# A change to a kernel

A Trainium2 kernel in raw Bass. Each change is traced through the code before it is run; then its result is given, and at the end why.

## The inputs

From the reference program:

~~~python
kernel_name = 'mk_adj_ffn_d2_adj_r2_4f2064'
~~~

The reference program's inputs, by name, type and shape:

~~~text
x: float32 [2048, 512]
adj: float32 [2048, 2048]
L0_gnn_W_seq: float32 [512, 512]
L0_gnn_a1: float32 [32]
L0_gnn_a2: float32 [32]
L0_gnn_W_out: float32 [512, 512]
L0_gnn_b_out: float32 [512]
L0_ffn_gate_w: float32 [512, 8]
L0_ffn_w_gate: float32 [8, 512, 384]
L0_ffn_w_up: float32 [8, 512, 384]
L0_ffn_w_down: float32 [8, 384, 512]
L1_ffn_Wr: float32 [512, 8]
L1_ffn_br: float32 [8]
L1_ffn_W1: float32 [8, 512, 2048]
L1_ffn_b1: float32 [8, 2048]
L1_ffn_W2: float32 [8, 2048, 512]
L1_ffn_b2: float32 [8, 512]
~~~

## The kernel

This version passes the check below. Parts that the changes do not touch are left out, as marked.

~~~python
from contextlib import ExitStack
import concourse.bass as bass
from concourse import mybir
F32 = mybir.dt.float32
F32R = mybir.dt.float32r
BF16 = mybir.dt.bfloat16
U32 = mybir.dt.uint32
I32 = mybir.dt.int32
ALU = mybir.AluOpType
ACT = mybir.ActivationFunctionType
AX = mybir.AxisListType
RMAX = bass.bass_isa.ReduceOp.max
P = 128
N = 2048
D = 512
NT = N // P
KD = D // P
H = 16
DH = D // H
E = 8
TOPK = 2
# ... lines 22 to 29 left out
EPS = 1e-5
# ... lines 31 to 35 left out
def rounds(eng, total, period, step, tail=2):
# ... lines 37 to 43 left out
class Chain:
    def __init__(self, eng, sem, passed=None):
        self.eng, self.sem, self.n, self.off, self.passed = eng, sem, 0, 0, passed
    def link(self, ins):
        self.n += 1
        ins.then_inc(self.sem, 1)
        self.hold()
    def hold(self):
        self.eng.wait_ge(self.sem, self.off + self.n)
        if self.passed is not None:
            self.eng.sem_inc(self.passed, 1)
    def loop(self, i, per_round):
        self.off = i * per_round
# ... lines 57 to 64 left out
    def sb(self, name, shape, dt=F32):
        return self.stack.enter_context(self.nc.sbuf_tensor(f"{self.tag}_{name}", shape, dt))
    def ps(self, name, shape, dt=F32):
        return self.stack.enter_context(self.nc.psum_tensor(f"{self.tag}_{name}", shape, dt))
    def sem(self, name):
        s = self.nc.alloc_semaphore(f"{self.tag}_{name}")
        SPENT.append(s)
        return s
def constants(nc, k):
    with ExitStack() as st:
        c = Ctx(nc, st, "const")
        filled, shaped = c.sem("filled"), c.sem("shaped")
        with nc.Block() as block:
            @block.gpsimd
            def _(pool):
# ... lines 80 to 89 left out
                pool.iota(k.expert_id[:], pattern=[[1, E]], base=0, channel_multiplier=0,
                          allow_small_or_imprecise_dtypes=True).then_inc(shaped, 1)
                pool.iota(k.block_start[:], pattern=[[BR, N // BR]], base=0, channel_multiplier=0,
                          allow_small_or_imprecise_dtypes=True).then_inc(shaped, 1)
                pool.iota(k.block_id[:], pattern=[[1, NB0]], base=0, channel_multiplier=0,
# ... lines 95 to 107 stand in the diff
            @block.vector
            def _(dve):
                ch = Chain(dve, ch_s)
                for n in range(NT):
                    dve.bn_aggr(mv[:, n, :], bn[:, n, :]).then_inc(ch_s, 1)
                ch.n = NT
                dve.wait_ge(ch_s, NT)
# ... lines 115 to 125 stand in the diff
                act.activation(root[:], var[:], ACT.Sqrt).then_inc(root_ready, 1)
def project_heads(nc, k, x_sb, mean, rstd, w_hi, w_lo, seq, s1, s2, adjT, adjT_dram, isolated, iso_row):
    with ExitStack() as st:
        c = Ctx(nc, st, "proj")
        FILL = 4
        xn = c.sb("xn", [P, 2, D])
# ... lines 132 to 145 left out
        with nc.Block() as block:
            @block.sync
            def _(sp):
                def spill(q):
                    sp.dma_start(adjT_dram[512 * q:512 * q + 512, :].rearrange("(t p) n -> p t n", p=P),
                                 adjT[:, 4 * q:4 * q + 4, :]).then_inc(spilled[q], 16)
                spill(3)
                sp.wait_ge(iso_kept, 1)
                sp.dma_start(iso_row.rearrange("a (t p) -> (a t) p", p=P), isoT[:]).then_inc(iso_wrote, 16)
                sp.wait_ge(iso_wrote, 16)
                sp.dma_start(iso[:], iso_row.to_broadcast([P, N])).then_inc(iso_in, 16)
                for q in range(3):
                    spill(q)
                for q in range(4):
                    sp.wait_ge(spilled[q], 16)
            @block.gpsimd
            def _(pool):
                pool.wait_ge(iso_cast, 1)
                for t in range(NT - FILL):
                    if t % 4 == 0:
                        pool.wait_ge(spilled[t // 4], 16)
                    pool.tensor_tensor(adjT[:, t, :], adjT[:, t, :], isob[:], ALU.add).then_inc(filled_p, 1)
            @block.scalar
            def _(act):
# ... lines 170 to 174 left out
                def step(t, u, at, left):
# ... lines 176 to 178 left out
                    act.copy(seq[:, t, :], out[u][:]).then_inc(copied, 1)
# ... lines 180 to 185 left out
            def _(dve):
# ... lines 187 to 189 left out
                def norm(t, u):
                    dve.tensor_scalar(xn[:, u, :], x_sb[:, t, :], mean[:, bass.ds(t, 1)], rstd[:, bass.ds(t, 1)],
                                      ALU.subtract, ALU.mult).then_inc(normed, 1)
# ... lines 193 to 195 left out
                def step(t, v, at, left):
# ... lines 197 to 205 left out
                    if v == 3:
# ... lines 207 to 209 left out
                        dve.tensor_tensor(a_t, a_t, isob[:], ALU.add).then_inc(filled_v, 1)
# ... lines 211 to 242 left out
def transpose_adj(nc, k, adj, adjT, isolated, rowsum, colsum, x, x_sb, bn, W_seq, a1, a2, w, w_hi, w_lo):
    with ExitStack() as st:
# ... lines 245 to 251 left out
        prod = c.sb("prod", [P, KD, H, DH])
        x_in = [c.sem(f"x_in{q}") for q in range(4)]
        cast, turned, kept, ended, stats = (c.sem(x) for x in ("cast", "turned", "kept", "ended", "stats"))
        w_in, halved, w_full, w_high, w_split = (c.sem(x) for x in ("w_in", "halved", "w_full", "w_high", "w_split"))
        passed = c.sem("passed")
        with nc.Block() as block:
            @block.sync
            def _(sp):
                for u in range(2):
                    sp.dma_start(a[:, u, :], adj[u * P:(u + 1) * P, :]).then_inc(loaded[u], 16)
                sp.dma_start(w[:, :, 0:D], W_seq.rearrange("(k p) n -> p k n", p=P)).then_inc(w_in, 16)
                sp.dma_start(a_rows[:, 0, :], a1.rearrange("(a d) -> a d", a=1).to_broadcast([P, DH])).then_inc(w_in, 16)
                sp.dma_start(a_rows[:, 1, :], a2.rearrange("(a d) -> a d", a=1).to_broadcast([P, DH])).then_inc(w_in, 16)
                with sp.Fori(1, NT // 2) as i:
                    for u in range(2):
                        sp.wait_ge(cast, 2 * i + u - 1)
                        sp.sem_inc(passed, 1)
                        sp.dma_start(a[:, u, :], adj[bass.ds((2 * i + u) * P, P), :]).then_inc(loaded[u], 16)
                for q in range(4):
                    sp.dma_start(x_sb[:, 4 * q:4 * q + 4, :],
                                 x[512 * q:512 * q + 512, :].rearrange("(t p) d -> p t d", p=P)).then_inc(x_in[q], 16)
            @block.gpsimd
            def _(pool):
                pool.wait_ge(w_in, 48)
                ch = Chain(pool, halved)
                for m in range(2):
                    for j in range(KD):
                        ch.link(pool.tensor_tensor(prod[:, j], w[:, j, 0:D].rearrange("p (h d) -> p h d", d=DH),
                                                   a_rows[:, m:m + 1, :].to_broadcast([P, H, DH]), ALU.mult))
                    width = DH // 2
                    while width > 1:
                        ch.link(pool.tensor_tensor(prod[:, :, :, 0:width], prod[:, :, :, 0:width],
                                                   prod[:, :, :, width:2 * width], ALU.add))
                        width //= 2
                    ch.link(pool.tensor_tensor(w[:, :, D + m * H:D + (m + 1) * H], prod[:, :, :, 0], prod[:, :, :, 1], ALU.add))
                pool.sem_inc(w_full, 1)
            @block.scalar
            def _(act):
                def cast_rows(t, u, fills):
                    act.wait_ge(loaded[u], 16 * fills)
                    act.wait_ge(turned, START + t - 1)
                    act.activation(ab[:, u, :], a[:, u, :], ACT.Copy, accum_out=rowsum[:, bass.ds(t, 1)]).then_inc(cast, 1)
                def step(t, u, at, left):
                    if left > 1:
                        cast_rows(t + 1, (u + 1) % 2, at(2) + (u + 1) // 2 + 1)
                act.wait_ge(loaded[0], 16)
                act.activation(ab[:, 0, :], a[:, 0, :], ACT.Copy, accum_out=rowsum[:, 0:1]).then_inc(cast, 1)
                rounds(act, NT, 2, step)
                act.wait_ge(w_full, 1)
                act.copy(w_hi[:], w[:]).then_inc(w_high, 1)
            @block.vector
            def _(dve):
                dve.sem_inc(kept, START)
                def step(t, u, at, left):
                    dve.wait_ge(turned, START + t + 1)
                    dve.tensor_copy(adjT[:, :, bass.ds(t * P, P)], turned_ps[u][:]).then_inc(kept, 1)
# ... lines 308 to 314 left out
                for n in range(NT):
                    if n % 4 == 0:
                        dve.wait_ge(x_in[n // 4], 16)
                    dve.bn_stats(bn[:, n, :], x_sb[:, n, :]).then_inc(stats, 1)
            @block.tensor
            def _(pe):
                pe.sem_inc(turned, START)
                def step(t, u, at, left):
                    pe.wait_ge(cast, t + 1)
                    pe.wait_ge(kept, START + t - 1)
                    for j in range(NT):
                        pe.transpose(turned_ps[u][:, j, :], ab[:, u, j * P:(j + 1) * P], k.identb[:])
                    for j in range(NT):
                        mm = pe.matmul(col_ps[:, j:j + 1], ab[:, u, j * P:(j + 1) * P], k.ones[:, 0:1], start=False,
                                       stop=False, skip_group_check=True)
                    mm.then_inc(turned, 1)
                pe.matmul(col_ps[:], k.zerob[:], k.zerob[:, 0:NT], start=True, stop=False, skip_group_check=True)
                rounds(pe, NT, 2, step)
def softmax_factors(nc, k, s1, s2, ea, eb, g, ns2, big_s2, s1_rows, rowsum, colsum, dinv):
    with ExitStack() as st:
# ... lines 335 to 340 left out
        deg, some, root, t = (c.sb(n, [P, NT]) for n in ("deg", "some", "root", "t"))
        s1T_ps = c.ps("s1T_ps", [H, NT, P])
        topped, maxed, difs, turned, kept, wrote = (c.sem(x) for x in ("topped", "maxed", "difs", "turned", "kept", "wrote"))
        ch_s, exps, deg_ready, rooted = c.sem("chain"), c.sem("exps"), c.sem("deg_ready"), c.sem("rooted")
        with nc.Block() as block:
            @block.vector
            def _(dve):
                dve.tensor_reduce(top[:], s2[:].rearrange("p t h -> p h t"), AX.X, ALU.max).then_inc(topped, 1)
                dve.tensor_scalar(ns2[:], s2[:], -1.0, None, ALU.mult).then_inc(ch_s, 1)
                dve.tensor_scalar(big_s2[:], s2[:], BIG, None, ALU.mult).then_inc(ch_s, 1)
# ... lines 351 to 353 left out
                ch = Chain(dve, ch_s)
                ch.n = 2
                dve.wait_ge(ch_s, 2)
                ch.link(dve.tensor_tensor(pos[:], s1[:], mrow, ALU.add))
                dve.tensor_scalar(pos[:], pos[:], 0.0, None, ALU.max).then_inc(difs, 1)
                dve.wait_ge(turned, 1)
                dve.tensor_copy(s1T[:], s1T_ps[:].rearrange("h t p -> h (t p)")).then_inc(kept, 1)
                ch.link(dve.tensor_tensor(deg[:], rowsum[:], colsum[:], ALU.add))
                ch.link(dve.tensor_scalar(deg[:], deg[:], 0.5, 1.0, ALU.mult, ALU.add))
# ... lines 363 to 373 stand in the diff
                pool.wait_ge(topped, 1)
                pool.partition_all_reduce(m[:], top[:], P, RMAX).then_inc(maxed, 1)
            @block.scalar
            def _(act):
                act.wait_ge(difs, 1)
                act.activation(ea[:], dif[:], ACT.Exp).then_inc(exps, 1)
                act.activation(eb[:], dif[:], ACT.Exp, scale=SLOPE).then_inc(exps, 1)
                act.wait_ge(difs, 2)
                act.activation(g[:], pos[:], ACT.Exp, scale=-(1.0 - SLOPE)).then_inc(exps, 1)
                act.wait_ge(deg_ready, 1)
                act.activation(root[:], deg[:], ACT.Sqrt).then_inc(rooted, 1)
            @block.tensor
            def _(pe):
                for n in range(NT):
                    mm = pe.transpose(s1T_ps[:, n, :], s1[:, n, :], k.ident[:])
                mm.then_inc(turned, 1)
            @block.sync
            def _(sp):
                sp.wait_ge(kept, 1)
                sp.dma_start(s1_rows, s1T[:]).then_inc(wrote, 16)
                sp.wait_ge(wrote, 16)
def attention(nc, k, adjT, seq, ea, eb, g, ns2, big_s2, s1_rows, tables):
    HB = NT // 2
    HW = N // 2
# ... lines 398 to 401 left out
    with ExitStack() as st:
# ... lines 403 to 421 left out
        def prepare(ch, h, b):
            v = vals[:].rearrange("p t (w c) -> p t w c", w=2)
            for w, e in ((0, ea), (1, eb)):
                f = e[:, :, bass.ds(h, 1)]
                ch.eng.tensor_tensor(v[:, :, w, 0:DH], seq[:, :, bass.ds(h * DH, DH)],
                                     f.to_broadcast([P, NT, DH]), ALU.mult).then_inc(ch.sem, 1)
                ch.eng.tensor_copy(v[:, :, w, DH:C1], f).then_inc(ch.sem, 1)
# ... lines 429 to 437 left out
        with nc.Block() as block:
            @block.sync
            def _(sp):
# ... lines 441 to 446 left out
                with sp.Fori(1, H // 2) as i:
                    for u in range(2):
# ... lines 449 to 452 left out
                        sp.dma_start(s1_row[:, u, :], s1_rows[bass.ds(2 * i + u, 1), :].to_broadcast([P, N])).then_inc(rows_in[u], 16)
                sp.wait_ge(cleared, 16 * len(tables))
            @block.scalar
            def _(act):
                with act.Fori(0, H // 2) as i:
                    for v in range(4):
                        u, half, n, h = v // 2, v % 2, 4 * i + v, 2 * i + v // 2
                        act.wait_ge(rows_in[u], 16 * (i + 1))
                        for j in range(NT):
                            if j not in STEPPED:
                                continue
                            src = s1_row[:, u, half * HW:(half + 1) * HW]
# ... lines 465 to 471 left out
            def _(pool):
                ch = Chain(pool, ch_p, passed_p)
                pool.wait_ge(parts_ready, 1)
                def head(h, u):
                    pool.wait_ge(mask_used, NT + 2 * NT * h)
                    pool.sem_inc(passed_p, 1)
                    prepare(ch, h + 1, 1 - u)
                    pool.sem_inc(parts_ready, 1)
                with pool.Fori(0, H // 2 - 1) as i:
                    ch.loop(i, 2 * LINKS)
                    head(2 * i, 0)
                    head(2 * i + 1, 1)
                assert ch.n == 2 * LINKS
                ch.off = (H // 2 - 2) * 2 * LINKS
                head(H - 2, 0)
            @block.vector
            def _(dve):
                ch = Chain(dve, ch_v)
                def masks(i, v, js):
# ... lines 491 to 493 left out
                    for j in js:
                        dve.wait_ge(mask_used, n * NT + j + 1)
                        at = adjT[:, j, half * HW:(half + 1) * HW]
                        if j not in STEPPED:
                            dve.scalar_tensor_tensor(out=mask[:, j, :], in0=s1_row[:, u, half * HW:(half + 1) * HW],
                                                     scalar=ns2[:, j, bass.ds(h, 1)], in1=at, op0=ALU.is_gt,
                                                     op1=ALU.mult).then_inc(masked, 1)
                        else:
                            q = STEPPED.index(j)
                            dve.wait_ge(stepped, n * len(STEPPED) + q + 1)
                            dve.tensor_tensor(mask[:, j, :], step[:, q % RD, :], at, ALU.mult).then_inc(masked, 1)
                def combine(i, v):
                    half, n, h = v % 2, 4 * i + v, 2 * i + v // 2
                    dve.wait_ge(mask_used, NT + (n + 1) * NT)
                    dve.tensor_reduce(sums[:], acc[v % 2][:, :, 0:6 * C1].rearrange("p b (s c) -> p b c s", s=3),
                                      AX.X, ALU.add).then_inc(acc_free, 1)
# ... lines 510 to 557 left out
    k.before = c.sb("before", [P, P], BF16)
# ... lines 559 to 565 left out
def project_out(nc, k, hid, x_dram, W_out, b_out, x_sb, bn):
    with ExitStack() as st:
# ... lines 568 to 581 left out
        passed, stats = c.sem("passed"), c.sem("stats")
        turned, high, low, summed = c.sem("turned"), c.sem("high"), c.sem("low"), c.sem("summed")
        staged, biased, negated, exped, added = c.sem("staged"), c.sem("biased"), c.sem("negated"), c.sem("exped"), c.sem("added")
        with nc.Block() as block:
            @block.sync
            def _(sp):
                sp.dma_start(w[:], W_out.rearrange("(k p) n -> p k n", p=P)).then_inc(loaded, 16)
                sp.dma_start(bias[:], b_out.rearrange("(a d) -> a d", a=1).to_broadcast([P, D])).then_inc(loaded, 16)
                for q in range(4):
                    sp.dma_start(x_sb[:, 4 * q:4 * q + 4, :],
                                 x_dram[512 * q:512 * q + 512, :].rearrange("(t p) d -> p t d", p=P)).then_inc(x_in, 16)
            @block.gpsimd
            def _(pool):
                def step(t, u, at, left):
                    pool.wait_ge(turned, START + t - 1)
                    pool.sem_inc(passed, 1)
                    pool.tensor_copy(tile[:, u, :], hid[:, t, :]).then_inc(staged, 1)
                for t in range(2):
                    pool.tensor_copy(tile[:, t, :], hid[:, t, :]).then_inc(staged, 1)
                with pool.Fori(1, NT // 2) as i:
                    for u in range(2):
                        step(2 * i + u, u, None, None)
# ... lines 604 to 675 left out
def route(nc, k, tag, x_sb, mean, rstd, W_r, b_r, xn, put_at, get_from, weight, block_expert, table=None, spill=None):
    capped = block_expert is None
    GROUPS = [slice(0, 2), slice(2, 4)] + [slice(n, n + 4) for n in range(4, NT, 4)]
    NG = len(GROUPS)
    G = max(g.stop - g.start for g in GROUPS)
    group_of = [g for g, tiles in enumerate(GROUPS) for _ in range(tiles.start, tiles.stop)]
    with ExitStack() as st:
# ... lines 683 to 712 left out
        loaded, stored, normed, turned, copied, scored, score_kept, backed = (
            c.sem(x) for x in ("loaded", "stored", "normed", "turned", "copied", "scored", "score_kept", "backed"))
        chosen_s, ranked, placed, put, gapped, exped, ch_s = (
# ... lines 716 to 718 left out
        with nc.Block() as block:
            @block.sync
            def _(sp):
                sp.dma_start(w[:], W_r.rearrange("(k p) e -> p k e", p=P)).then_inc(loaded, 16)
                if b_r is not None:
                    sp.dma_start(bias[:], b_r.rearrange("(a d) -> a d", a=1).to_broadcast([P, E])).then_inc(loaded, 16)
                if spill is not None:
                    for q in range(4):
                        sp.dma_start(spill[512 * q:512 * q + 512, :].rearrange("(t p) d -> p t d", p=P),
                                     x_sb[:, 4 * q:4 * q + 4, :]).then_inc(stored, 16)
                    sp.wait_ge(stored, 64)
            if capped:
                @block.gpsimd
                def _(pool):
                    for g in range(NG):
                        pool.wait_ge(placed, g + 1)
                        dispatch(pool, xn, put_at, table, put, members(g))
                    pool.wait_ge(put, SENT)
# ... lines 737 to 753 left out
            def _(pe):
# ... lines 755 to 769 left out
                def rank(g):
                    pe.wait_ge(chosen_s, g + 1)
                    tiles = GROUPS[g]
                    pe.matmul(rank_ps[:, tiles, :], k.before[:], sel[:, tiles, :], start=True, stop=True)
                    pe.matmul(total_ps[:, tiles, :], k.ones[:], sel[:, tiles, :], start=True, stop=True).then_inc(ranked, 1)
# ... lines 775 to 779 left out
                pe.wait_ge(loaded, 16 if b_r is None else 32)
# ... lines 781 to 785 left out
            def _(dve):
                for n in range(NT):
                    dve.tensor_scalar(xn[:, n, :], x_sb[:, n, :], mean[:, n:n + 1], rstd[:, n:n + 1],
                                      ALU.subtract, ALU.mult).then_inc(normed, 1)
# ... lines 790 to 797 left out
                def choose(g):
                    tiles = GROUPS[g]
# ... lines 800 to 804 left out
                    for n in members(g):
                        dve.max(best[:, n, :], logits[:, n, :]).then_inc(ch_s, 1)
                    ch.n += len(members(g))
                    ch.hold()
                    for n in members(g):
                        dve.max_index(best_id[:, n, :], best[:, n, :], logits[:, n, :]).then_inc(ch_s, 1)
# ... lines 811 to 813 left out
                    for q in range(TOPK):
                        dve.tensor_tensor(hot[q][:, tiles, :], spread(k.expert_id[:], len(members(g))),
                                          chosen[:, tiles, q:q + 1].to_broadcast([P, len(members(g)), E]), ALU.is_equal).then_inc(ch_s, 1)
                    ch.n += TOPK
                    ch.hold()
                    dve.tensor_tensor(sel[:, tiles, :], hot[0][:, tiles, :], hot[1][:, tiles, :], ALU.add).then_inc(chosen_s, 1)
                def rank(g):
                    tiles = GROUPS[g]
# ... lines 822 to 825 left out
                def pick(out, values, tiles):
                    for q in range(TOPK):
                        dve.tensor_tensor(t[q][:, tiles, :], hot[q][:, tiles, :], values[:, tiles, :], ALU.mult).then_inc(ch_s, 1)
                    ch.n += TOPK
                    ch.hold()
                    for q in range(TOPK):
                        dve.tensor_reduce(out[:, q, tiles], t[q][:, tiles, :], AX.X, ALU.add).then_inc(ch_s, 1)
                    ch.n += TOPK
                    ch.hold()
                def place(tiles):
# ... lines 836 to 841 left out
                    if not capped:
                        dve.tensor_copy(get_from[:, :, tiles], slot[:, :, tiles]).then_inc(placed, 1)
                        dve.tensor_copy(put_at[:, :, tiles], slot[:, :, tiles]).then_inc(placed, 1)
# ... lines 845 to 847 left out
                    ch.link(dve.tensor_tensor(far[:, :, tiles], far[:, :, tiles], slot[:, :, tiles], ALU.add))
                    dve.tensor_copy(put_at[:, :, tiles], far[:, :, tiles]).then_inc(placed, 1)
                    ch.link(dve.tensor_copy(get_from[:, :, tiles], slot[:, :, tiles]))
# ... lines 851 to 856 left out
                if not capped:
                    ch.link(dve.tensor_tensor(cmp[:], before_tile[:, NT:NT + 1, :].rearrange("p a e -> p e a").to_broadcast([P, E, N // BR]),
                                              k.block_start[:].rearrange("p (a t) -> p a t", a=1).to_broadcast([P, E, N // BR]), ALU.is_gt))
                    ch.link(dve.tensor_reduce(blocks[:], cmp[:], AX.X, ALU.add))
                    ch.link(dve.memset(ends[:, 0:1], 0.0))
                    for e in range(E):
                        ch.link(dve.tensor_tensor(ends[:, e + 1:e + 2], ends[:, e:e + 1], blocks[:, e:e + 1], ALU.add))
                    ch.link(dve.tensor_tensor(cmpb[:], spread(ends[:, 1:E + 1], NB0),
                                              k.block_id[:].rearrange("p (b a) -> p b a", a=1).to_broadcast([P, NB0, E]), ALU.is_le))
                    ch.link(dve.tensor_reduce(blk[:], cmpb[:], AX.X, ALU.add))
                    ch.link(dve.tensor_scalar(block_expert[:], blk[:], float(E - 1), None, ALU.min))
                    ch.link(dve.tensor_scalar(ends[:], ends[:], float(BR), None, ALU.mult))
                    place(slice(0, NT))
                dve.wait_ge(exped, 1)
                ch.link(dve.tensor_scalar(gap[:], tail[:], 1.0, None, ALU.add))
                ch.link(dve.reciprocal(weight[:, 0, :], gap[:]))
                ch.link(dve.tensor_tensor(weight[:, 1, :], weight[:, 0, :], tail[:], ALU.mult))
                if capped:
                    ch.link(dve.tensor_tensor(weight[:], weight[:], kept[:], ALU.mult))
def dispatch(pool, xn, put_at, table, put, tiles):
    for n in tiles:
        for q in range(TOPK):
# ... lines 879 to 920 stand in the diff
    with ExitStack() as st:
        c = Ctx(nc, st, "moe0")
        x, y = xn[:, 0:4, :], xn[:, 4:6, :]
        put = c.sem("put")
# ... lines 925 to 940 left out
        stored = [c.sem(f"stored{u}") for u in range(2)]
# ... lines 942 to 948 left out
        with nc.Block() as block:
            @block.sync
            def _(sp):
                sp.sem_inc(stored[0], 16)
                sp.sem_inc(stored[1], 16)
                def load_rows(p, r):
                    sp.dma_start(x[:, 2 * r:2 * r + 2, :], table[bass.ds(p * BR, BR), :].rearrange("(s q) d -> q s d", q=P)).then_inc(x_in[r], 16)
                def load_weights(p, r):
                    ex = sp.value_load(block_expert[0:1, bass.ds(p, 1)], min_val=0, max_val=E - 1)
                    for dst, src in zip(raws[r], (w_gate, w_up, w_down)):
                        sp.dma_start(dst[:], src[bass.ds(ex, 1), :, :].rearrange("a (k q) i -> q (a k) i", q=P)).then_inc(w_in[r], 16)
                def store(b, u):
                    sp.wait_ge(evac, b + 1)
                    sp.sem_inc(passed_s, 1)
                    sp.dma_start(returned[bass.ds(b * P, P), :], y[:, u, :]).then_inc(stored[u], 16)
# ... lines 964 to 984 left out
                for u in range(2):
                    sp.wait_ge(stored[u], 16 * (NB0 + 1))
            @block.gpsimd
            def _(pool):
                dispatch(pool, xn, put_at, table, put, range(NT))
                pool.wait_ge(put, SENT)
# ... lines 991 to 1054 left out
            def _(dve):
# ... lines 1056 to 1061 left out
                def gate_up(b, v):
                    dve.wait_ge(gated, b + 1)
                    dve.tensor_tensor(h[v % 2][:], sg[:, v % 2, :], u_ps[v % 2][:, 0:I0], ALU.mult).then_inc(hidden, 1)
# ... lines 1065 to 1070 left out
                def step(b, v, at, left):
# ... lines 1072 to 1077 left out
                    dve.wait_ge(stored[u], 16 * (at(2) + v // 2 + 1))
# ... lines 1079 to 1083 left out
                for n in range(3):
                    split_w(0, 0, n)
                split_x(0, 0)
                gate_up(0, 0)
                split_x(1, 1)
# ... lines 1089 to 1098 stand in the diff
        at = c.sb("at", [P, R, HW], BF16)
        s = [c.sb(f"s{r}", [P, HW], F32R) for r in range(R)]
        acc = [c.ps(f"acc{b}", [P, D]) for b in range(HB)]
# ... lines 1102 to 1113 stand in the diff
                for half in range(2):
                    for j in range(NT):
                        if half or j >= R:
# ... lines 1117 to 1132 stand in the diff
                    if j >= R:
                        dve.wait_ge(low, j - R + 1)
                        dve.wait_ge(kept, j - R + 1)
                    dve.tensor_scalar(z_tile(j), src[:, j, :], mean[:, j:j + 1], z_scale[:, j:j + 1],
                                      ALU.subtract, ALU.mult).then_inc(made, 1)
                def finish(half):
# ... lines 1139 to 1185 stand in the diff
            def _(pe):
                pe.sem_inc(used, R)
                pe.sem_inc(read, HB)
                with pe.Fori(0, 2) as half:
                    for j in range(NT):
                        pe.wait_ge(built, half * NT + j + 1)
                        pe.wait_ge(low, j + 1)
                        for b in range(HB):
# ... lines 1194 to 1196 left out
                            pe.matmul(acc[b][:], lhs, z_hi[:, j, :], start=(j == 0), stop=False)
                            mm = pe.matmul(acc[b][:], lhs, z_lo[:, j, :], start=False, stop=(j == NT - 1))
# ... lines 1199 to 1204 left out
def experts_mlp(nc, k, x_sb, table, W1, b1, W2, b2, returned, x_from):
    MC = D // P
    NC = HID // 512
    R = 4
    with ExitStack() as st:
# ... lines 1210 to 1230 left out
        up, act_done, h_high, h_low, down, y_done, stored = (
            c.sem(n) for n in ("up", "act_done", "h_high", "h_low", "down", "y_done", "stored"))
        passed_s, passed_p = c.sem("passed_sp"), c.sem("passed_pool")
        x_back = c.sem("x_back")
        with nc.Block() as block:
            @block.sync
            def _(sp):
                sp.sem_inc(stored, 16)
                sp.dma_start(b1_rows[:], b1.rearrange("e (m p) -> (e m) p", p=P)).then_inc(b1_in, 16)
                def chunk(e, n):
                    src = W1[bass.ds(e, 1), :, n * 512:(n + 1) * 512] if n < NC else \
                        W2[bass.ds(e, 1), (n - NC) * 512:(n - NC + 1) * 512, :]
                    sp.dma_start(raw[:, n % R], src.rearrange("a (k p) i -> p (a k) i", p=P)).then_inc(raw_in[n % R], 16)
                def store(e):
                    sp.wait_ge(y_done, START + CT * (e + 1))
                    sp.sem_inc(passed_s, 1)
                    sp.dma_start(returned[bass.ds(e * CAP, CAP), :].rearrange("(s p) d -> p s d", p=P), y[:]).then_inc(stored, 16)
                def rows(e):
                    sp.dma_start(x[:], table[bass.ds(e * CAP, CAP), :].rearrange("(s p) d -> p s d", p=P)).then_inc(x_in, 16)
# ... lines 1250 to 1272 left out
                sp.wait_ge(stored, 16 * (E + 1))
                sp.wait_ge(x_back, 64)
            @block.tensor
            def _(pe):
# ... lines 1277 to 1309 left out
                def expert(e, last):
# ... lines 1311 to 1313 left out
                    for n in range(NC):
                        down_chunk(e, n)
                        if n == 1 and not last:
# ... lines 1317 to 1322 left out
            def _(act):
# ... lines 1324 to 1332 left out
                def x_parts(e):
                    for j in range(KD):
                        act.wait_ge(turned, KD * e + j + 1)
                        act.copy(x_hi[:, j, :], xT_ps[j % 2][:]).then_inc(x_high, 1)
                def gelus(e, n):
                    for m in range(MC):
                        g = (HID // P) * e + n * MC + m
                        act.wait_ge(up, g + 1)
                        act.wait_ge(h_low, START + (HID // P) * e + max(n * MC + m - 1, 0))
                        act.activation(hf[:, m % 2, :], h_ps[m % 2][:], ACT.Gelu,
                                       bias=b1_col[:, bass.ds(e, 1), n * MC + m]).then_inc(act_done, 1)
# ... lines 1344 to 1351 stand in the diff
                        w_part(e, n + 2)
                    for n in range(NC):
                        if n == 1 and not last:
                            x_parts(e + 1)
                        if n < NC - 2:
                            w_part(e, NC + n + 2)
                        elif not last:
# ... lines 1359 to 1363 left out
            def _(dve):
# ... lines 1365 to 1369 left out
                def x_parts(e):
                    for j in range(KD):
                        dve.wait_ge(x_high, KD * e + j + 1)
                        dve.tensor_tensor(x_lo[:, j, :], xT_ps[j % 2][:], x_hi[:, j, :], ALU.subtract).then_inc(x_low, 1)
# ... lines 1374 to 1376 left out
                        dve.tensor_tensor(h_lo[n * MC + m][:], hf[:, m % 2, :], h_hi[n * MC + m][:], ALU.subtract).then_inc(h_low, 1)
                def finish(e):
                    dve.wait_ge(down, NC * (e + 1))
                    dve.wait_ge(b2_in, 16 * (e + 1))
                    dve.wait_ge(stored, 16 * e + 16)
# ... lines 1382 to 1389 stand in the diff
                        w_part(e, n + 2)
                    for n in range(NC):
                        if n == 1 and not last:
                            x_parts(e + 1)
                        if n < NC - 2:
                            w_part(e, NC + n + 2)
                        elif not last:
# ... lines 1397 to 1402 left out
            def _(pool):
                with pool.Fori(0, E) as e:
                    pool.wait_ge(y_done, START + CT * e + 0)
                    pool.sem_inc(passed_p, 1)
                    pool.dma_start(b2_row[:], b2[bass.ds(e, 1), :].to_broadcast([P, D])).then_inc(b2_in, 16)
def graph_moe_kernel(nc, x, adj, W_seq, a1, a2, W_out, b_out, gate_w, w_gate, w_up, w_down, Wr, br, W1, b1, W2, b2, out):
    rows0, rows1 = NB0 * BR, E * CAP
    def scratch(name, shape):
        return nc.dram_tensor(name, shape, F32, kind="Internal").ap()
    s1_rows, iso_row = scratch("s1_rows", [H, N]), scratch("iso_row", [1, N])
    sent0, back0 = scratch("sent0", [rows0, D]), scratch("back0", [rows0, D])
    sent1, back1 = scratch("sent1", [rows1, D]), scratch("back1", [rows1, D])
    x3 = scratch("x3", [N, D])
    SPENT.clear()
    adjT_dram = nc.dram_tensor("adjT_dram", [N, N], BF16, kind="Internal").ap()
    with ExitStack() as st:
        c = Ctx(nc, st, "all")
        k = make_constants(nc, c)
        mean, rstd, dinv = c.sb("mean", [P, NT]), c.sb("rstd", [P, NT]), c.sb("dinv", [P, NT])
        bn = c.sb("bn", [P, NT, 6])
        put_at, get_from = c.sb("put_at", [P, TOPK, NT], U32), c.sb("get_from", [P, TOPK, NT], U32)
        weight = c.sb("weight", [P, TOPK, NT])
        constants(nc, k)
        with ExitStack() as st1:
            c1 = Ctx(nc, st1, "one")
            seq = c1.sb("seq", [P, NT, D])
            with ExitStack() as st2:
# ... lines 1430 to 1433 left out
                with ExitStack() as st3:
                    c3 = Ctx(nc, st3, "first")
                    x_in, w = c3.sb("x", [P, NT, D]), c3.sb("w", [P, KD, WC])
                    w_hi, w_lo = c3.sb("w_hi", [P, KD, WC], F32R), c3.sb("w_lo", [P, KD, WC], F32R)
                    transpose_adj(nc, k, adj, adjT, isolated, rowsum, colsum, x, x_in, bn, W_seq, a1, a2, w, w_hi, w_lo)
                    norm_stats(nc, "norm0", bn, mean, rstd)
                    project_heads(nc, k, x_in, mean, rstd, w_hi, w_lo, seq, s1, s2, adjT, adjT_dram, isolated, iso_row)
                softmax_factors(nc, k, s1, s2, ea, eb, g, ns2, big_s2, s1_rows, rowsum, colsum, dinv)
                attention(nc, k, adjT, seq, ea, eb, g, ns2, big_s2, s1_rows, [sent0, sent1])
            recycle(nc)
            with ExitStack() as st2:
                c2 = Ctx(nc, st2, "two")
                x_sb, block_expert = c2.sb("x", [P, NT, D]), c2.sb("block_expert", [P, NB0], I32)
                project_out(nc, k, seq, x, W_out, b_out, x_sb, bn)
                norm_stats(nc, "norm1", bn, mean, rstd)
# ... lines 1449 to 1468 stand in the diff
_OUTS = [((2048, 512), 'float32')]
def kernel(**inputs):
    import numpy as _np
    import concourse.bacc as _bacc
# ... lines 1473 to 1485 left out
    got = tuple(r.results[0][f"out_{i}_dram"] for i in range(len(_OUTS)))
    return got[0]
~~~

## The check

Each version is built for the chip and then run in the instruction-level simulator with its race detector on. The run must end, and the outputs must be finite and agree with the reference within bounds. A version can fail by a data race, a semaphore race, a deadlock, NaN or inf, wrong values, a read of memory that it has not written, or a refusal by the build. The simulator fills memory that was never written with NaN and refuses most reads of bytes that still belong to an earlier tile.

## Change 1, to the kernel above

~~~diff
--- before.py
+++ after.py
@@ -95,13 +95,18 @@
                           allow_small_or_imprecise_dtypes=True).then_inc(shaped, 1)
                 pool.wait_ge(shaped, 5)
                 pool.tensor_copy(k.identb[:], k.ident[:]).then_inc(shaped, 1)
+def newton_rsqrt(ch, out, root, value, t):
+    ch.link(ch.eng.reciprocal(out, root))
+    ch.link(ch.eng.tensor_tensor(t, out, out, ALU.mult))
+    ch.link(ch.eng.tensor_tensor(t, t, value, ALU.mult))
+    ch.link(ch.eng.tensor_scalar(t, t, -0.5, 1.5, ALU.mult, ALU.add))
+    ch.link(ch.eng.tensor_tensor(out, out, t, ALU.mult))
 def norm_stats(nc, tag, bn, mean, rstd):
     with ExitStack() as st:
         c = Ctx(nc, st, tag)
         mv = c.sb("mv", [P, NT, 2])
         var = c.sb("var", [P, NT])
         root = c.sb("root", [P, NT])
-        r0 = c.sb("r0", [P, NT])
         t = c.sb("t", [P, NT])
         ch_s, var_ready, root_ready = c.sem("chain"), c.sem("var_ready"), c.sem("root_ready")
         with nc.Block() as block:
@@ -115,11 +120,7 @@
                 ch.link(dve.tensor_copy(mean[:], mv[:, :, 0]))
                 dve.tensor_scalar(var[:], mv[:, :, 1], EPS, None, ALU.add).then_inc(var_ready, 1)
                 dve.wait_ge(root_ready, 1)
-                ch.link(dve.reciprocal(r0[:], root[:]))
-                ch.link(dve.tensor_tensor(t[:], r0[:], r0[:], ALU.mult))
-                ch.link(dve.tensor_tensor(t[:], t[:], var[:], ALU.mult))
-                ch.link(dve.tensor_scalar(t[:], t[:], -0.5, 1.5, ALU.mult, ALU.add))
-                dve.tensor_tensor(rstd[:], r0[:], t[:], ALU.mult).then_inc(ch_s, 1)
+                newton_rsqrt(ch, rstd[:], root[:], var[:], t[:])
             @block.scalar
             def _(act):
                 act.wait_ge(var_ready, 1)
@@ -363,11 +364,7 @@
                 ch.link(dve.tensor_scalar(some[:], deg[:], 0.0, None, ALU.is_gt))
                 dve.tensor_scalar(deg[:], deg[:], 1e-30, None, ALU.max).then_inc(deg_ready, 1)
                 dve.wait_ge(rooted, 1)
-                ch.link(dve.reciprocal(dinv[:], root[:]))
-                ch.link(dve.tensor_tensor(t[:], dinv[:], dinv[:], ALU.mult))
-                ch.link(dve.tensor_tensor(t[:], t[:], deg[:], ALU.mult))
-                ch.link(dve.tensor_scalar(t[:], t[:], -0.5, 1.5, ALU.mult, ALU.add))
-                ch.link(dve.tensor_tensor(dinv[:], dinv[:], t[:], ALU.mult))
+                newton_rsqrt(ch, dinv[:], root[:], deg[:], t[:])
                 dve.tensor_tensor(dinv[:], dinv[:], some[:], ALU.mult).then_inc(ch_s, 1)
             @block.gpsimd
             def _(pool):
@@ -879,42 +876,45 @@
             pool.indirect_dma_start(out=table, out_offset=bass.IndirectOffsetOnAxis(ap=put_at[:, q, n:n + 1], axis=0),
                                     in_=xn[:, n, :], in_offset=None, bounds_check=table.shape[0] - 1,
                                     oob_is_err=False).then_inc(put, 16)
-def gather_experts(nc, tag, table, get_from, weight, x_sb, bn=None, out=None):
+def gather_rows(pool, table, get_from, y, got, added, tiles):
+    R = len(got)
+    for n in range(TOPK * tiles.start, TOPK * tiles.stop):
+        if n >= R:
+            pool.wait_ge(added, n - R + 1)
+        pool.indirect_dma_start(out=y[:, n % R, :], out_offset=None, in_=table,
+                                in_offset=bass.IndirectOffsetOnAxis(ap=get_from[:, n % TOPK, n // TOPK:n // TOPK + 1], axis=0)
+                                ).then_inc(got[n % R], 16)
+def add_rows(dve, tile, y, got, added, weight, x_sb):
+    R = len(got)
+    for q in range(TOPK):
+        n = TOPK * tile + q
+        dve.wait_ge(got[n % R], 16 * (n // R + 1))
+        if q:
+            dve.wait_ge(added, n)
+        dve.scalar_tensor_tensor(out=x_sb[:, tile, :], in0=y[:, n % R, :], scalar=weight[:, q, tile:tile + 1],
+                                 in1=x_sb[:, tile, :], op0=ALU.mult, op1=ALU.add).then_inc(added, 1)
+def combine_out(nc, tag, table, get_from, weight, x_sb, out):
     with ExitStack() as st:
         c = Ctx(nc, st, tag)
-        R = 8
+        R = 12
         y = c.sb("y", [P, R, D])
         got = [c.sem(f"got{r}") for r in range(R)]
-        added, stored, stats = (c.sem(n) for n in ("added", "stored", "stats"))
+        added, stored = c.sem("added"), c.sem("stored")
         with nc.Block() as block:
             @block.gpsimd
             def _(pool):
-                for n in range(NT * TOPK):
-                    if n >= R:
-                        pool.wait_ge(added, n - R + 1)
-                    pool.indirect_dma_start(out=y[:, n % R, :], out_offset=None, in_=table,
-                                            in_offset=bass.IndirectOffsetOnAxis(ap=get_from[:, n % TOPK, n // TOPK:n // TOPK + 1], axis=0)
-                                            ).then_inc(got[n % R], 16)
+                gather_rows(pool, table, get_from, y, got, added, range(NT))
             @block.vector
             def _(dve):
-                for n in range(NT * TOPK):
-                    tile, q = n // TOPK, n % TOPK
-                    dve.wait_ge(got[n % R], 16 * (n // R + 1))
-                    if n:
-                        dve.wait_ge(added, n)
-                    dve.scalar_tensor_tensor(out=x_sb[:, tile, :], in0=y[:, n % R, :], scalar=weight[:, q, tile:tile + 1],
-                                             in1=x_sb[:, tile, :], op0=ALU.mult, op1=ALU.add).then_inc(added, 1)
-                    if bn is not None and q == TOPK - 1:
-                        dve.wait_ge(added, n + 1)
-                        dve.bn_stats(bn[:, tile, :], x_sb[:, tile, :]).then_inc(stats, 1)
-            if out is not None:
-                @block.sync
-                def _(sp):
-                    for q in range(4):
-                        sp.wait_ge(added, 8 * q + 8)
-                        sp.dma_start(out[512 * q:512 * q + 512, :].rearrange("(t p) d -> p t d", p=P),
-                                     x_sb[:, 4 * q:4 * q + 4, :]).then_inc(stored, 16)
-                    sp.wait_ge(stored, 64)
+                for tile in range(NT):
+                    add_rows(dve, tile, y, got, added, weight, x_sb)
+            @block.sync
+            def _(sp):
+                for first, last in ((0, 4), (4, 8), (8, 12), (12, 14), (14, 15), (15, 16)):
+                    sp.wait_ge(added, TOPK * last)
+                    sp.dma_start(out[first * P:last * P, :].rearrange("(t p) d -> p t d", p=P),
+                                 x_sb[:, first:last, :]).then_inc(stored, 16)
+                sp.wait_ge(stored, 96)
 def experts_gated(nc, k, block_expert, xn, put_at, table, w_gate, w_up, w_down, returned):
     STEPS = NB0 * BR // P
     PERIOD = 4
@@ -1089,10 +1089,12 @@
                 split_h(0, 0)
                 split_next(0, lambda n: 0)
                 rounds(dve, STEPS, PERIOD, step, 3)
-def graph_product(nc, tag, adjT_dram, adj, src, norm, z_hi, z_lo, out, bn):
+def graph_product(nc, tag, adjT_dram, adj, src, gather, dinv, z_hi, z_lo, out, bn):
     HB = NT // 2
     HW = N // 2
     R = 4
+    G = 4
+    RY = 8
     with ExitStack() as st:
         c = Ctx(nc, st, tag)
         a = c.sb("a", [P, R, HW])
@@ -1102,12 +1104,17 @@
         loaded = [c.sem(f"loaded{r}") for r in range(R)]
         built, used, summed, read, stats = (c.sem(n) for n in ("built", "used", "summed", "read", "stats"))
         scales, made, high, low, kept = (c.sem(n) for n in ("scales", "made", "high", "low", "kept"))
-        if norm is not None:
-            mean, rstd, dinv = norm
+        if gather is not None:
+            table, get_from, weight = gather
+            y = c.sb("y", [P, RY, D])
             z = c.sb("z", [P, R, D])
-            half_dinv, z_scale = c.sb("half_dinv", [P, NT]), c.sb("z_scale", [P, NT])
+            half_dinv, z_scale, mean, var, root, rstd, t = (
+                c.sb(n, [P, NT]) for n in ("half_dinv", "z_scale", "mean", "var", "root", "rstd", "t"))
+            mv = c.sb("mv", [P, NT, 2])
+            got = [c.sem(f"got{r}") for r in range(RY)]
+            added, varied, rooted, ch_s = (c.sem(n) for n in ("added", "varied", "rooted", "chain"))
         def z_tile(j):
-            return z[:, j % R, :] if norm is not None else src[:, j, :]
+            return z[:, j % R, :] if gather is not None else src[:, j, :]
         with nc.Block() as block:
             @block.sync
             def _(sp):
@@ -1117,16 +1124,23 @@
                             sp.wait_ge(built, half * NT + j - R + 1)
                         cols = slice(half * HW, (half + 1) * HW)
                         sp.dma_start(at[:, j % R, :], adjT_dram[j * P:(j + 1) * P, cols]).then_inc(loaded[j % R], 16)
-                        if adj is not None:
+                        if gather is not None:
                             sp.dma_start(a[:, j % R, :], adj[j * P:(j + 1) * P, cols]).then_inc(loaded[j % R], 16)
             def build(eng, half, j):
                 eng.wait_ge(used, half * NT + j + 1)
-                per = 16 if adj is None else 32
+                per = 16 if gather is None else 32
                 eng.wait_ge(loaded[j % R], per * (half * (NT // R) + j // R + 1))
-                if adj is not None:
+                if gather is not None:
                     eng.tensor_tensor(s[j % R][:], a[:, j % R, :], at[:, j % R, :], ALU.add).then_inc(built, 1)
                 else:
                     eng.copy(s[j % R][:], at[:, j % R, :]).then_inc(built, 1)
+            if gather is not None:
+                @block.gpsimd
+                def _(pool):
+                    for g in range(NT // G):
+                        gather_rows(pool, table, get_from, y, got, added, range(g * G, g * G + G))
+                        for j in range(g * G, g * G + G):
+                            build(pool, 0, j)
             @block.vector
             def _(dve):
                 def make(j):
@@ -1139,47 +1153,66 @@
                     for b in range(HB):
                         o = out[:, half * HB + b, :]
                         dve.wait_ge(summed, half * HB + b + 1)
-                        if norm is not None:
+                        if gather is not None:
                             dve.scalar_tensor_tensor(out=o, in0=acc[b][:], scalar=half_dinv[:, half * HB + b:half * HB + b + 1],
                                                      in1=o, op0=ALU.mult, op1=ALU.add).then_inc(read, 1)
                         else:
                             dve.tensor_tensor(o, acc[b][:], o, ALU.add).then_inc(read, 1)
-                    if bn is not None:
+                    if gather is None:
                         dve.wait_ge(read, (half + 2) * HB)
                         for b in range(HB):
                             dve.bn_stats(bn[:, half * HB + b, :], out[:, half * HB + b, :]).then_inc(stats, 1)
-                if norm is not None:
-                    dve.tensor_scalar(half_dinv[:], dinv[:], 0.5, None, ALU.mult).then_inc(scales, 1)
-                    dve.tensor_tensor(z_scale[:], rstd[:], dinv[:], ALU.mult).then_inc(scales, 1)
-                    dve.wait_ge(scales, 2)
-                    make(0)
-                    make(1)
-                for j in range(NT):
-                    if adj is not None:
-                        build(dve, 0, j)
-                    if norm is not None and j + 2 < NT:
-                        make(j + 2)
+                def split(j):
                     dve.wait_ge(high, j + 1)
                     dve.tensor_tensor(z_lo[:, j, :], z_tile(j), z_hi[:, j, :], ALU.subtract).then_inc(low, 1)
-                if norm is not None:
+                if gather is None:
+                    for j in range(NT):
+                        split(j)
+                else:
+                    ch = Chain(dve, ch_s)
+                    ch.link(dve.tensor_scalar(half_dinv[:], dinv[:], 0.5, None, ALU.mult))
+                    for g in range(NT // G):
+                        tiles = slice(g * G, g * G + G)
+                        for n in range(g * G, g * G + G):
+                            add_rows(dve, n, y, got, added, weight, src)
+                            dve.wait_ge(added, TOPK * n + TOPK)
+                            ch.link(dve.bn_stats(bn[:, n, :], src[:, n, :]))
+                        for n in range(g * G, g * G + G):
+                            dve.bn_aggr(mv[:, n, :], bn[:, n, :]).then_inc(ch_s, 1)
+                        ch.n += G
+                        ch.hold()
+                        dve.tensor_scalar(var[:, tiles], mv[:, tiles, 1], EPS, None, ALU.add).then_inc(varied, 1)
+                        ch.link(dve.tensor_copy(mean[:, tiles], mv[:, tiles, 0]))
+                        dve.wait_ge(rooted, g + 1)
+                        newton_rsqrt(ch, rstd[:, tiles], root[:, tiles], var[:, tiles], t[:, tiles])
+                        ch.link(dve.tensor_tensor(z_scale[:, tiles], rstd[:, tiles], dinv[:, tiles], ALU.mult))
+                        for j in range(g * G, g * G + G):
+                            make(j)
+                        for j in range(g * G, g * G + G):
+                            split(j)
+                if gather is not None:
                     dve.wait_ge(kept, NT)
-                for j in range(R - 1) if adj is not None else ():
+                for j in range(R - 1) if gather is not None else ():
                     build(dve, 1, j)
                 finish(0)
-                for j in range(R - 1, NT) if adj is not None else ():
+                for j in range(R - 1, NT) if gather is not None else ():
                     build(dve, 1, j)
                 finish(1)
             @block.scalar
             def _(act):
                 for j in range(NT):
-                    if norm is not None:
+                    if gather is not None:
+                        if j % G == 0:
+                            tiles = slice(j, j + G)
+                            act.wait_ge(varied, j // G + 1)
+                            act.activation(root[:, tiles], var[:, tiles], ACT.Sqrt).then_inc(rooted, 1)
                         act.wait_ge(made, j + 1)
                     act.copy(z_hi[:, j, :], z_tile(j)).then_inc(high, 1)
-                    if norm is not None:
+                    if gather is not None:
                         act.activation(out[:, j, :], z_tile(j), ACT.Copy, scale=dinv[:, j:j + 1]).then_inc(kept, 1)
-                    if adj is None:
+                    if gather is None:
                         build(act, 0, j)
-                if adj is None:
+                if gather is None:
                     for j in range(NT):
                         build(act, 1, j)
             @block.tensor
@@ -1344,8 +1377,8 @@
                         act.wait_ge(act_done, g + 3)
                         act.copy(h_hi[n * MC + m][:], hf[:, m % 2, :]).then_inc(h_high, 1)
                 w_part(0, 0)
+                x_parts(0)
                 w_part(0, 1)
-                x_parts(0)
                 def expert_(e, last):
                     for n in range(NC):
                         gelus(e, n)
@@ -1382,8 +1415,8 @@
                     for s in range(CT):
                         dve.tensor_tensor(y[:, s, :], y_ps[s][:], b2_row[:], ALU.add).then_inc(y_done, 1)
                 w_part(0, 0)
+                x_parts(0)
                 w_part(0, 1)
-                x_parts(0)
                 def expert_(e, last):
                     for n in range(NC):
                         h_parts(e, n)
@@ -1449,20 +1482,18 @@
                 xn = seq
                 route(nc, k, "route0", x_sb, mean, rstd, gate_w, None, xn, put_at, get_from, weight, block_expert)
                 experts_gated(nc, k, block_expert, xn, put_at, sent0, w_gate, w_up, w_down, back0)
-                gather_experts(nc, "get0", back0, get_from, weight, x_sb, bn=bn)
-                norm_stats(nc, "norm2", bn, mean, rstd)
                 recycle(nc)
                 with ExitStack() as st3:
                     c3 = Ctx(nc, st3, "diffuse")
                     z_hi, z_lo = c3.sb("z_hi", [P, NT, D], F32R), c3.sb("z_lo", [P, NT, D], F32R)
-                    graph_product(nc, "sym", adjT_dram, adj, x_sb, (mean, rstd, dinv), z_hi, z_lo, seq, None)
-                    graph_product(nc, "prod", adjT_dram, None, seq, None, z_hi, z_lo, x_sb, bn)
+                    graph_product(nc, "sym", adjT_dram, adj, x_sb, (back0, get_from, weight), dinv, z_hi, z_lo, seq, bn)
+                    graph_product(nc, "prod", adjT_dram, None, seq, None, None, z_hi, z_lo, x_sb, bn)
                 norm_stats(nc, "norm3", bn, mean, rstd)
                 route(nc, k, "route1", x_sb, mean, rstd, Wr, br, xn, put_at, get_from, weight, None, table=sent1,
                       spill=x3)
             recycle(nc)
             experts_mlp(nc, k, xn, sent1, W1, b1, W2, b2, back1, x3)
-            gather_experts(nc, "get1", back1, get_from, weight, xn, out=out)
+            combine_out(nc, "get1", back1, get_from, weight, xn, out)
 _INS = ['x', 'adj', 'L0_gnn_W_seq', 'L0_gnn_a1', 'L0_gnn_a2', 'L0_gnn_W_out', 'L0_gnn_b_out', 'L0_ffn_gate_w',
         'L0_ffn_w_gate', 'L0_ffn_w_up', 'L0_ffn_w_down', 'L1_ffn_Wr', 'L1_ffn_br', 'L1_ffn_W1', 'L1_ffn_b1',
         'L1_ffn_W2', 'L1_ffn_b2']
~~~

### Trace

**Step 1. Hunks in order.**
- `newton_rsqrt` is new. It replaces inline chains in `norm_stats` (`r0` is gone and the reciprocal lands in `rstd`) and in `softmax_factors`.
- `gather_experts` is split into `gather_rows`, `add_rows` and `combine_out`. The last has R = 12, six output DMAs and `stored` waited at 96.
- `graph_product` takes `gather` and `dinv`. It gains `y` (8 slots), small tiles, `got[8]`, `added`, `varied`, `rooted` and `ch_s`.
- A gpsimd block there gathers rows and runs `build(pool, 0, j)`. The vector block is regrouped by G = 4, and the scalar block gains a Sqrt per group.
- `experts_mlp`: `x_parts(0)` moves before `w_part(0, 1)` on both act and dve.
- Main: `gather_experts` "get0" and `norm_stats` "norm2" go, and `recycle(nc)` now follows `experts_gated`.

**Step 2. `newton_rsqrt`.** Can a stale operand be read? Each op is a `ch.link`, which waits for its own completion. In `norm_stats`, `root_ready` follows act's read of `var`, which followed `var_ready`, so `var` has landed. In `softmax_factors`, `rooted` does the same for `deg`. The arithmetic matches the removed lines. The final rstd write now has a wait as well. Nothing is lost.

**Step 3. `gather_rows` and `add_rows` with RY = 8.** Group 0 gives n = 0..7 with no wait. Group 1 gives n = 8..15 with `added` >= 1..8. Group 3 gives n = 24..31 with `added` >= 17..24. Slot n%8 was read by add number n-8, whose completion makes `added` n-7 = n-R+1. `got[n % R]` is waited at 16*(n//8+1), and only one gather per slot is in flight, so DMA completions do not mix. For q = 1 the wait `added` >= n covers the first add into the same tile. `bn_stats` follows `wait_ge(added, TOPK * n + TOPK)`.

**Step 4. `combine_out` with R = 12.** The last n = 31 uses slot 7 with target 16*3 = 48, and slot 7 receives n = 7, 19, 31. The output waits are 8, 16, 24, 28, 30, 32. Tiles 0..15 are all stored by six DMAs, totalling 96. All increments of `added` come from dve, whose queue is strict FIFO. This agrees.

**Step 5. Statistics, z and the act block.** Group 0: bn tiles 0..3 are linked, four `bn_aggr` are held, then `var` raises `varied` to 1. Act takes Sqrt on columns 0..3 and raises `rooted` to 1; dve then computes rstd and z_scale, each linked. `make(0..3)` fills four z slots; act copies z_hi and writes `out`; `split(0..3)` raises `low` to 4. Group 1: `make(4)` waits `low` >= 1 and `kept` >= 1, both reachable. The last group's `make(15)` waits 12 and 12. `half_dinv` is linked before use. The unused `scales` semaphore has no remaining wait on the printed lines.

**Step 6. Is there a cycle through pool?** Pool group 0: builds j = 0..3 wait `used` >= 1..4, met by `pe.sem_inc(used, R)`. Group 1 gathers need dve's group 0 adds. Builds 4..7 need PE done with j = 0..3, which needs `low` 4, coming from dve group 0. Dve group 2 needs pool's gathers 16..23, behind those builds, and PE does not need dve group 2 for them. The pattern repeats for group 3, so no cycle appears.

**Step 7. Space and operand rules.** Per partition, x_sb 32 KiB, seq 32, z_hi and z_lo 64, a 16, at 8, s 16, z 8, y 16 sum to 192 KiB plus under 1 KiB of `graph_product`'s own small tiles. Constants are partly left out but look small against about 208 KiB. The pool build reads `a` and `at` and writes `s`, all in SBUF, so GpSimd's PSUM ban is not touched. The Trainium skill does not say anything against an F32R output there.

**Step 8. `built` has two incrementing engines now.** Pool increments for half 0, counts 1..16, and dve for half 1, counts 17..32. PE waits `built` >= half*16+j+1, and sync waits `built` >= half*16+j-3. What orders dve's first half-1 increment after pool's sixteenth?

`build(dve, 1, 0)` waits:
- `used` >= 17: 4 initial plus 13, meaning PE finished j = 0..12 (assuming one increment per j, as the initial R implies; the line is left out).
- `loaded[0]` >= 32*(4+0+1) = 160: the loads of half 1, j = 0, which sync issues after `built` >= 16+0-4+1 = 13.

Before that, dve waited `kept` >= 16 and `high` >= 16, both from act. The last `got` target comes from gathers n = 24..31, which pool issues before builds 12..15. None of these needs pool's build 13, 14 or 15.

**Step 9. Following that gap.** Pool completes build 12, so `built` = 13. Sync loads half 1 tile 0, PE finishes j = 12, and `used` = 17. Dve adds into s[0] and increments `built` to 14 while pool's build 13 may still be running or not started. PE's half 0 wait for j = 13 is `built` >= 14, so either pool's increment 13 or dve's increment can meet it. If dve's meets it, PE reads s[1] before pool has written tile 13 there. Sync's wait of 14 for half 1, j = 1 could likewise reload a[1] and at[1] under pool's read.

**Step 10. Does another line close it?** PE's j = 13 also waits `low` >= 14, which is dve's split and says nothing about pool. Pool's queue order covers pool only, and the engines are independent. Dve's builds 1 and 2 need `used` 18 and 19, which again pass through PE's ambiguous waits. Before the change dve made every build of both halves, so the count was monotone on one engine. In the second call act makes all of them, which stays sound. Likely timing favours pool, because dve needs a new DMA first, but timing is no ordering.

**Step 11. Remaining places.** The moved `recycle` follows blocks whose semaphores are spent. The `experts_mlp` reorder is the same on act and dve: x parts need `turned` and x_high/x_low, while the four-deep raw ring is not exhausted by chunk 1 waiting. PE's and sync's opening lines are left out, and no printed line shows a cycle.

**Step 12. Weighing.** Values on the usual schedule should be right, and no deadlock was found. The one fault is `built`, shared by pool and dve without an edge between pool's counts 14..16 and dve's first increments. It should be met in "sym" as a wait that different engines' increments can satisfy, with a data race on `s` behind it. A semaphore race is forecast.

Verdict before the run: it fails with a semaphore race (chance of passing: 20 in 100).

### Result

The version failed with a semaphore race.

~~~text
SemaphoreRace: DVE (I-6128) increments semaphore 104:sym_built from 16 to 17 and is not ordered after SP (I-5623)'s wait for it >= 14, which can be met by Pool (I-5830) (incremented it to 14) and also by this update: on hardware the wait may pass after either.
~~~

## Trying a fix

Steps 8 and 9 found this: `sym_built` is the shared `built`, Pool (I-5830) made its count 14, and DVE's 16 to 17 is `build(dve, 1, 0)`. SP's wait for 14 reloads half 1, j = 1. DVE's increment must follow Pool's sixteenth, which one wait supplies.

~~~diff
--- before.py
+++ after.py
@@ -1193,4 +1193,5 @@
                 if gather is not None:
                     dve.wait_ge(kept, NT)
+                    dve.wait_ge(built, NT)
                 for j in range(R - 1) if gather is not None else ():
                     build(dve, 1, j)
~~~

DVE now passes `built` >= 16 before its own increments, so all of them follow the Pool increments that every wait up to 16 counts; later waits count DVE's in queue order. Pool's build 15 needs `used` >= 16, likely PE's j = 11, and `low` has already reached 16, so no cycle appears. No space is added. A fault hidden behind this one, in the left-out lines or the reordered `experts_mlp`, is the remaining risk. Chance of passing: 85 in 100.

The patched version passed the check.

The run confirms that the added wait satisfies the race detector without a deadlock; the patched version was not run on a chip. This cures the fault: Pool's sixteenth increment now precedes DVE's first for both PE and SP. It gives up DVE's half-1 start beside Pool's last builds. Order after the exposed waits would also do. A semaphore per half would serve too, but PE's one wait inside `pe.Fori(0, 2)` serves both halves, so that loop would have to be changed. PE's j = 11 rests on a left-out line.

## Why change 1 failed

The rule behind the message: an increment that a wait did not count, but that could meet it in place of one that it counted, must be ordered after the wait, or after the increments that the wait counted. Before the change DVE made every build of both halves in this call, so its queue order gave each count one meaning.

The Trainium skill's overview says engines run in parallel and synchronize only through semaphores, so a chip could take the bad order too. That was not run.

The trace in hindsight. The forecast of the failure was right. Steps 8 and 9 decided it, and step 9 already gives the SP wait that the message names.

One slip: step 11 says "The moved `recycle`", but that line did not move; `gather_experts` and `norm_stats` before it were removed.

Step 8 assumed one `used` increment per j, on a left-out line. Step 11's PE and sync openings, and step 7's constants, were also unseen. The passing run settles, for the simulator, the doubts on space, a Pool F32R output and a cycle. The second exposure, PE's wait, was named by no run; in the patched version the same DVE wait on `built` covers it.

To carry over. When part of a ring's producing work moves to another engine but keeps one counting semaphore, check, for each wait that the first engine's increments are meant to meet, that the second engine's first increment is ordered after that wait or after the increments it counts; slot and load waits a ring's depth behind need not give that order.
